# A change to a kernel

A Trainium2 kernel in raw Bass. Each change is traced through the code before it is run; then its result is given, and at the end why.

## The inputs

From the reference program:

~~~python
kernel_name = 'mk_decoder_preln_d2_seqx_r8_2b75ac'
~~~

The reference program's inputs, by name, type and shape:

~~~text
x: float32 [1, 1024, 128]
ctx_1024: float32 [1, 6404, 128]
L0_attn_Wq: float32 [128, 128]
L0_attn_bq: float32 [128]
L0_attn_Wk: float32 [128, 128]
L0_attn_bk: float32 [128]
L0_attn_Wv: float32 [128, 128]
L0_attn_bv: float32 [128]
L0_attn_Wfb: float32 [256, 128]
L0_attn_bfb: float32 [128]
L0_attn_Wo: float32 [128, 128]
L0_attn_bo: float32 [128]
L0_attn_g1: float32 [128]
L0_attn_b1: float32 [128]
L0_attn_g2: float32 [128]
L0_attn_b2: float32 [128]
L0_xattn_Wq: float32 [128, 128]
L0_xattn_bq: float32 [128]
L0_xattn_Wk: float32 [128, 128]
L0_xattn_bk: float32 [128]
L0_xattn_Wv: float32 [128, 128]
L0_xattn_bv: float32 [128]
L0_xattn_gamma: float32 [128]
L0_xattn_beta: float32 [128]
L0_ffn_w_freq_real: float32 [128, 128]
L0_ffn_w_freq_imag: float32 [128, 128]
L0_ffn_bias: float32 [128]
L1_attn_q_proj: float32 [128, 128]
L1_attn_k_proj: float32 [128, 128]
L1_attn_v_proj: float32 [128, 128]
L1_attn_o_proj: float32 [128, 128]
L1_xattn_W: float32 [128, 128]
L1_xattn_b: float32 [128]
L1_ffn_W1: float32 [8, 128, 512]
L1_ffn_b1: float32 [8, 512]
L1_ffn_W2: float32 [8, 512, 128]
L1_ffn_b2: float32 [8, 128]
L1_ffn_gate_W: float32 [128, 8]
L1_ffn_shared_W: float32 [128, 128]
L1_ffn_shared_b: float32 [128]
L1_ffn_gamma: float32 [128]
L1_ffn_beta: float32 [128]
~~~

## The kernel

This version passes the check below. Parts that the changes do not touch are left out, as marked.

~~~python
from contextlib import ExitStack
import concourse.bass as bass
from concourse import mybir
ALU = mybir.AluOpType
ACT = mybir.ActivationFunctionType
AX = mybir.AxisListType
F32 = mybir.dt.float32
F16 = mybir.dt.float16
BF16 = mybir.dt.bfloat16
P = 128
TOKENS = 1024
TT = TOKENS // P
HALF = 512
HT = HALF // P
# ... lines 15 to 17 left out
HEADS, HD = 16, 8
GROUPS = 4
HPG = HEADS // GROUPS
STRIP = 32
EXPERTS, HIDDEN = 8, 512
HC = HIDDEN // P
VROW = P + 2
QW = 256
QT = QW // P
QCHUNKS = TOKENS // QW
MASKED = -1.0e30
Q_LOW, K_LOW, MAX_ROWS = slice(16, 24), slice(8, 16), slice(24, 26)
# ... lines 30 to 35 left out
ROWS = ["L0_attn_bfb", "L0_attn_bo", "L0_xattn_bv", "L0_xattn_gamma", "L0_xattn_beta", "L0_ffn_bias",
        "L1_ffn_shared_b", "L1_ffn_gamma", "L1_ffn_beta"]
WSCALE = 64.0
def decoder_kernel(nc, a, out):
    with ExitStack() as ctx:
        def sb(name, shape, dt=F32):
            return ctx.enter_context(nc.sbuf_tensor(name, shape, dt))
        def sem(name):
            return ctx.enter_context(nc.semaphore(name))
        PS = ctx.enter_context(nc.psum_tensor("PS", [P, 8, HALF], F32))
        X = sb("X", [P, TT, P])
        XN = sb("XN", [P, TT, P])
        XT = sb("XT", [P, TOKENS])
        NAT = sb("NAT", [P, TT, P])
        BIG = sb("BIG", [P, (KT + 1) * HALF])
        CT = sb("CT", [P, 2, CTX], F16)
        CTH, CTL = CT[:, 0, :], CT[:, 1, :]
        IDH = sb("IDH", [P, P], F16)
        VT16 = sb("VT16", [TAIL, 2, P], F16)
        QH = sb("QH", [P, TOKENS], F16)
        QL = sb("QL", [P, TOKENS], F16)
        VN = sb("VN", [P, KT, VROW])
        VTAIL = sb("VTAIL", [TAIL, VROW])
        RM = sb("RM", [P, 2, HALF])
        RJ = sb("RJ", [P, QW])
        OT = sb("OT", [P, TOKENS])
# ... lines 62 to 73 left out
        W = {n: SQUARES[:, k, :] for k, n in enumerate(SQ)}
        COLUMNS = sb("COLUMNS", [P, len(COLS)])
        C = {n: COLUMNS[:, k:k + 1] for k, n in enumerate(COLS)}
        ROWS_ALL = sb("ROWS_ALL", [P, len(ROWS), P])
        R = {n: ROWS_ALL[:, k, :] for k, n in enumerate(ROWS)}
# ... lines 79 to 93 left out
        s_x, s_sq, s_late, s_vec, s_mask, s_ctx, s_out = (sem(n) for n in (
            "x_loaded", "early_squares_loaded", "late_squares_loaded", "vectors_loaded", "masks_loaded", "context_loaded",
            "out_stored"))
        s_const, s_rows = sem("constants_set"), sem("rows_loaded")
        s_stats, s_aggr, s_var, s_rstd, s_normed, s_turned, s_xt = (sem(n) for n in (
            "norm_stats", "norm_aggregated", "norm_variance", "norm_rstd", "norm_applied", "norm_turned", "norm_xt"))
        s_centred, s_gain_added = sem("norm_centred"), sem("norm_gain_added")
        s_ctx_turned, s_ctx_hi, s_ctx_lo, s_ctx_kept, s_idh = (sem(n) for n in (
            "context_turned", "context_high", "context_low", "context_kept", "fp16_identity"))
        calls = {"norm": 0}
        def norm_stage(src, dst, eps, scale=1.0, bias=0.0, turn=True, loaded=None, alongside=None,
                       with_pe=None, with_act=None, pool_after=None, gain=None, store=False):
# ... lines 106 to 109 left out
            if gain is not None:
                calls["gains"] += 1
            if turn:
                calls["turns"] += 1
            with nc.Block() as block:
                @block.vector
                def _(dve):
                    if loaded is not None:
                        dve.wait_ge(loaded, 16)
                    def statistics(h):
# ... lines 120 to 125 left out
                        own = slice(h * HT, (h + 1) * HT)
                        dve.tensor_scalar(VE[:, own], MV[:, own, 1], eps, None, ALU.add).then_inc(s_var, 1)
# ... lines 128 to 132 left out
                    def centre(h):
                        for t in range(h * HT, (h + 1) * HT):
                            dve.scalar_tensor_tensor(out=dst[:, t, :], in0=src[:, t, :], scalar=MV[:, t, 0:1], in1=gain,
                                                     op0=ALU.subtract, op1=ALU.mult).then_inc(s_centred, 1)
                    def gain_and_add(h):
                        dve.wait_ge(s_rstd, 2 * n + h + 1)
                        for t in range(h * HT, (h + 1) * HT):
                            dve.wait_ge(s_centred, gains * TT + t + 1)
                            dve.scalar_tensor_tensor(out=X[:, t, :], in0=dst[:, t, :], scalar=RS[:, t:t + 1],
                                                     in1=X[:, t, :], op0=ALU.mult, op1=ALU.add
# ... lines 143 to 145 left out
                    if gain is None:
# ... lines 147 to 154 left out
                def _(pool):
                    for h in range(2):
                        own = slice(h * HT, (h + 1) * HT)
                        pool.wait_ge(s_var, 2 * n + h + 1)
                        pool.tensor_tensor(RS[:, own], VE[:, own], NEGHALF[:, own], ALU.pow).then_inc(s_rstd, 1)
                    if pool_after is not None:
                        pool_after(pool)
                if alongside is not None:
                    block.sync(alongside)
                if store:
                    @block.sync
                    def _(sp):
                        to = out[0].rearrange("(t p) d -> p t d", p=P)
                        for h in range(2):
                            sp.wait_ge(s_gain_added, gains * TT + (h + 1) * HT)
                            own = slice(h * HT, (h + 1) * HT)
                            sp.dma_start(to[:, own, :], X[:, own, :]).then_inc(s_out, 16)
                        sp.wait_ge(s_out, 32)
                if not turn and with_pe is not None:
                    block.tensor(with_pe)
                    block.scalar(with_act)
                if turn:
# ... lines 177 to 185 left out
                    def _(act):
                        if with_act is not None:
                            with_act(act)
                        for h in range(2):
                            act.wait_ge(s_turned, turns * TT + (h + 1) * HT)
                            act.activation(XT[:, h * HALF:(h + 1) * HALF], PS[:, h, :], ACT.Identity,
# ... lines 192 to 195 left out
        with nc.Block() as block:
            @block.sync
            def _(sp):
                sp.dma_start(X[:, :, :], a["x"][0].rearrange("(t p) d -> p t d", p=P)).then_inc(s_x, 16)
# ... lines 200 to 211 left out
        def lot_of(b):
            if b == CTX_LOTS - 1:
                return VTAIL[:, 0:P], VT16[:, :, :], TAIL, slice(KT * P, CTX)
            tiles = slice(4 * b, min(4 * b + 4, KT))
            return CN[:, tiles, :], CN16[:, :, tiles, :], P, slice(tiles.start * P, tiles.stop * P)
# ... lines 217 to 230 left out
        def turn_lots(pe, lots):
            for b in lots:
                _, parts, rows, cols = lot_of(b)
# ... lines 234 to 236 left out
                for k in range(2):
                    for t in range((cols.stop - cols.start + P - 1) // P):
                        src = parts[:, k, t, :] if b < CTX_LOTS - 1 else parts[:, k, :]
                        mm = pe.transpose(turned_bank(b)[:, k, t * P:t * P + rows], src, IDH[0:rows, 0:rows])
                mm.then_inc(s_ctx_turned, 1)
# ... lines 242 to 250 left out
        def early_loads(sp):
# ... lines 252 to 256 left out
            sp.dma_start(ROWS_ALL[:, :, :].rearrange("p k d -> p (k d)"), a["rows"].partition_broadcast(P)
# ... lines 258 to 262 left out
        norm_stage(X, XN, 1e-5, turn=False, loaded=s_x, alongside=early_loads)
        norm_stage(XN, XN, 1e-6, scale=C["L0_attn_g1"][:, 0:1], bias=C["L0_attn_b1"][:, 0:1])
        PADW = TOKENS + 4
        CHUNKS = 3
        CW = (TOKENS + 2) // CHUNKS
        TW = CW // 3
# ... lines 269 to 271 left out
        PR = work(at, 3, TOKENS + 2)
        PV = work(at + 3 * (TOKENS + 2), 3, TOKENS + 2)
        at += 6 * (TOKENS + 2)
        LM = work(at, TOKENS + 2)
        LA = work(at + TOKENS + 2, TOKENS + 2)
        LRN = BIG[0:TW, 0:CHUNKS * 3 * HEADS].rearrange("p (c k h) -> p c k h", c=CHUNKS, h=HEADS)
        LRW = BIG[0:TW, 512:512 + CHUNKS * 3 * P].rearrange("p (c h d) -> p c h d", c=CHUNKS, d=HD)
        (s_lrw, s_lp, s_lq, s_pad, s_prod, s_lsc, s_lmx, s_lsub, s_lexp, s_lsum, s_lst, s_lrc, s_lex, s_lpv, s_lpa,
         s_la, s_lz, s_lzc) = (
            sem(n) for n in (
# ... lines 282 to 286 left out
        CENTRES = [slice(c * CW, (c + 1) * CW) for c in range(CHUNKS)]
        TURN_BANK = (6, 7, 1)
        SPREAD_BANK = (6, 7, 0)
# ... lines 290 to 294 left out
        with nc.Block() as block:
            @block.tensor
            def _(pe):
                for k, (i, h) in enumerate(HALVES):
                    w = ("L0_attn_Wq", "L0_attn_Wk", "L0_attn_Wv")[i]
                    pe.matmul(PS[:, k, :], W[w], XT[:, h * HALF:(h + 1) * HALF], start=True,
                              stop=True).then_inc(s_lp, 1)
                def scores(c):
# ... lines 303 to 305 left out
                    for j in range(3):
                        pe.wait_ge(s_prod, 3 * c + j + 1)
                        mm = pe.matmul(PS[:, 3 * (c % 2) + j, 0:CW], W["blocks"], PR[:, j, CENTRES[c]], start=True,
                                       stop=True)
                    mm.then_inc(s_lsc, 1)
                def turn_sums(c):
                    pe.wait_ge(s_lsum, 2 * c + 2)
                    for k in range(3):
                        mm = pe.matmul(PS[0:TW, TURN_BANK[c], k * HEADS:(k + 1) * HEADS],
                                       LM[:, c * CW + k * TW:c * CW + (k + 1) * TW], ident[:, 0:P:HD], start=True,
                                       stop=True)
                    mm.then_inc(s_lst, 1)
                def spread(c):
                    pe.wait_ge(s_lrw, c + 1)
                    for k in range(3):
                        mm = pe.matmul(PS[:, SPREAD_BANK[c], k * TW:(k + 1) * TW],
                                       LRW[:, c, k * HEADS:(k + 1) * HEADS, :].rearrange("p h d -> p (h d)"),
                                       ident[0:TW, 0:TW], start=True, stop=True)
                    mm.then_inc(s_lex, 1)
# ... lines 325 to 345 left out
            def _(act):
                act.activation(IDH[:, :], ident, ACT.Copy).then_inc(s_idh, 1)
                for k, (i, h) in enumerate(HALVES):
                    v, b = ((LQ, "L0_attn_bq"), (LK, "L0_attn_bk"), (LV, "L0_attn_bv"))[i]
                    act.wait_ge(s_lp, k + 1)
                    act.activation(v[:, 2 + h * HALF:2 + (h + 1) * HALF], PS[:, k, :], ACT.Identity,
# ... lines 352 to 359 left out
                for c in range(CHUNKS):
                    act.wait_ge(s_lrc, c + 1)
                    act.activation(LRW[:, c, :, :], LRN[:, c, :, :].rearrange("p k h -> p (k h)").unsqueeze(2)
                                   .broadcast_to([TW, 3 * HEADS, HD]), ACT.Copy).then_inc(s_lrw, 1)
# ... lines 364 to 379 left out
            def _(dve):
# ... lines 381 to 385 left out
                def shift(c):
# ... lines 387 to 389 left out
                    dve.tensor_reduce(LM[:, CENTRES[c]], s.rearrange("p j q -> p q j"), AX.X,
# ... lines 391 to 401 left out
                def invert(c):
                    dve.wait_ge(s_lst, c + 1)
                    dve.reciprocal(LRN[:, c, :, :], PS[0:TW, TURN_BANK[c], 0:3 * HEADS].rearrange(
                        "p (k h) -> p k h", h=HEADS)).then_inc(s_lrc, 1)
# ... lines 406 to 437 left out
                for h in range(2):
                    dve.wait_ge(s_lz, (h + 1) * HT)
                    dve.tensor_tensor(NAT[:, h * HT:(h + 1) * HT, :],
                                      PS[:, MIX_BANK[h], :].rearrange("p (t d) -> p t d", d=P),
                                      R["L0_attn_bfb"].unsqueeze(1).broadcast_to([P, HT, P]),
                                      ALU.add).then_inc(s_lzc, 1)
        s_fa, s_fac, s_fm, s_fmc = (sem(n) for n in ("mix_parts", "mix_parts_copied", "mix_matrix", "mix_matrix_copied"))
# ... lines 445 to 459 left out
        norm_stage(NAT, NAT, 1e-6, scale=C["L0_attn_g2"][:, 0:1], bias=C["L0_attn_b2"][:, 0:1], alongside=late_loads,
# ... lines 461 to 463 left out
        s_lin, s_linb, s_ling, s_linx = (sem(n) for n in (
            "linear_done", "linear_biased", "linear_gelu", "linear_added"))
        def linear_stage(weight, bias_row, gelu, meanwhile=None, lots=()):
# ... lines 467 to 470 left out
            with nc.Block() as block:
# ... lines 472 to 480 left out
                def _(dve):
                    for h in range(2):
                        dve.wait_ge(s_lin, n * TT + (h + 1) * HT)
                        dve.tensor_tensor(NAT[:, h * HT:(h + 1) * HT, :],
# ... lines 485 to 488 left out
                    for h in range(2):
# ... lines 490 to 493 left out
                        v = X[:, h * HT:(h + 1) * HT, :]
                        dve.tensor_tensor(v, v, NAT[:, h * HT:(h + 1) * HT, :], ALU.add).then_inc(s_linx, 1)
                if gelu:
                    @block.scalar
                    def _(act):
                        for h in range(2):
                            act.wait_ge(s_linb, 2 * n + h + 1)
                            v = NAT[:, h * HT:(h + 1) * HT, :]
                            act.activation(v, v, ACT.Gelu).then_inc(s_ling, 1)
        linear_stage(W["L0_attn_Wo"][:, :], R["L0_attn_bo"], True, lots=LOTS_TURNED[1])
        s_q, s_qs, s_qf, s_qh, s_ql, s_cb, s_cbs = (sem(n) for n in (
            "cross_q", "cross_q_biased", "cross_q_folded", "cross_q_high", "cross_q_low", "cross_key_bias",
            "cross_key_bias_kept"))
        s_sc, s_scc, s_ring, s_joined, s_mt, s_mr, s_dg, s_mb = (sem(n) for n in (
            "cross_scores", "cross_scores_copied", "score_bank_maximum_taken", "cross_max_joined", "cross_max_turned",
            "cross_max_rows", "cross_max_diagonal", "cross_max_spread"))
        s_sub, s_pr, s_pv, s_rl, s_fin = (sem(n) for n in (
            "cross_shifted", "cross_probs", "cross_values", "cross_sum_recip", "cross_chunk_finished"))
        s_ont, s_onk, s_on, s_of = (sem(n) for n in (
            "cross_out_turned", "cross_out_turned_kept", "cross_out", "cross_finished"))
        QF = work(KT * HALF - TOKENS, TOKENS)
        CB = sb("CB", [P, TT])
        EXPT, s_expt = sb("EXPT", [P, 1]), sem("exp_table")
        ROWSET = sb("ROWSET", [P, 3, HPG])
        ROWSUM = sb("ROWSUM", [P, 3])
        ROWKIND = sb("ROWKIND", [P, 3])
        s_rowset, s_rowkind = sem("head_row_sets"), sem("head_row_kinds")
        def head_row_kinds(dve):
            rows = ident.rearrange("p (i r) -> p i r", r=STRIP)
            for k, own in enumerate((Q_LOW, K_LOW, MAX_ROWS)):
                dve.tensor_reduce(ROWSET[:, k, :], rows[:, :, own], AX.X, ALU.add).then_inc(s_rowset, 1)
            dve.wait_ge(s_rowset, 3)
            dve.tensor_reduce(ROWSUM[:, :], ROWSET[:, :, :], AX.X, ALU.add).then_inc(s_rowset, 1)
# ... lines 527 to 531 left out
        def query_stage(w_query, query_bias, w_fold, key_bias, lots=()):
            n = xc["n"]
            with nc.Block() as block:
                @block.tensor
                def _(pe):
                    for h in range(2):
                        pe.matmul(PS[:, h, :], w_query, XT[:, h * HALF:(h + 1) * HALF], start=True,
                                  stop=True).then_inc(s_q, 1)
                    turn_lots(pe, lots)
                    for h in range(2):
                        pe.wait_ge(s_qs, 2 * n + h + 1)
                        pe.matmul(PS[:, 2 + h, :], w_fold, QF[:, h * HALF:(h + 1) * HALF], start=True,
                                  stop=True).then_inc(s_qf, 1)
                    for t in range(TT):
                        mm = pe.matmul(PS[:, 4, t:t + 1], QF[:, t * P:(t + 1) * P], key_bias, start=True, stop=True)
                    mm.then_inc(s_cb, 1)
                @block.scalar
                def _(act):
                    for h in range(2):
                        act.wait_ge(s_q, 2 * n + h + 1)
                        act.activation(QF[:, h * HALF:(h + 1) * HALF], PS[:, h, :], ACT.Identity,
                                       bias=query_bias).then_inc(s_qs, 1)
                    for h in range(2):
                        act.wait_ge(s_qf, 2 * n + h + 1)
                        act.activation(QH[:, h * HALF:(h + 1) * HALF], PS[:, 2 + h, :], ACT.Copy).then_inc(s_qh, 1)
                @block.vector
                def _(dve):
# ... lines 559 to 561 left out
                    for h in range(2):
                        dve.wait_ge(s_qh, 2 * n + h + 1)
                        dve.tensor_tensor(QL[:, h * HALF:(h + 1) * HALF], PS[:, 2 + h, :],
                                          QH[:, h * HALF:(h + 1) * HALF], ALU.subtract).then_inc(s_ql, 1)
# ... lines 566 to 568 left out
        MAX_BANK, OUT_BANK = (4, 5), (6, 7)
# ... lines 570 to 574 left out
        def attend(finish, meanwhile=None):
# ... lines 576 to 589 left out
            def slot(b):
                j = chunk(b)[1]
                at = (b % SLOTS) * HALF
# ... lines 593 to 596 left out
            with nc.Block() as block:
# ... lines 598 to 600 left out
                def _(pe):
                    def score(b):
                        c, j = chunk(b)
                        qs = slice(c * QW, (c + 1) * QW)
                        if item_of(b) - (base + n * QCHUNKS) >= SCORE_BANKS:
                            pe.wait_ge(s_ring, item_of(b) - SCORE_BANKS + 1)
                        for k in range(1 if j == BLOCKS - 1 else 2):
                            keys = slice((2 * j + k) * P, min((2 * j + k + 1) * P, CTX))
# ... lines 609 to 611 left out
                            mm = pe.matmul(o, CTL[:, keys], QH[:, qs], start=False, stop=True)
                        mm.then_inc(s_sc, 1)
                    def values(b):
# ... lines 615 to 618 left out
                        for k in range(1 if j == BLOCKS - 1 else 2):
                            v = VTAIL[:, 0:P + 1] if j == BLOCKS - 1 else VN[:, 2 * j + k, 0:P + 1]
                            for t in range(QT):
                                mm = pe.matmul(PS[:, OUT_BANK[c % 2], t * QW:t * QW + P + 1],
# ... lines 623 to 625 left out
                        mm.then_inc(s_pv, 1)
                    def turn_maxima(c):
                        pe.wait_ge(s_ring, turn_item(c) - SCORE_BANKS + 1)
                        pe.wait_ge(s_joined, n * QCHUNKS + c + 1)
                        for t in range(QT):
                            mm = pe.transpose(PS[:, bank_of(turn_item(c)), t * P:(t + 1) * P],
                                              RJ[:, t * P:(t + 1) * P], ident[:, :])
                        mm.then_inc(s_mt, 1)
# ... lines 634 to 666 left out
                def _(dve):
# ... lines 668 to 687 left out
                    def row_maxima(c):
                        done = n * QCHUNKS + c
                        dve.wait_ge(s_mt, done + 1)
                        dve.tensor_reduce(MX[:, :], PS[:, bank_of(turn_item(c)), 0:QW].rearrange(
                            "p (k q) -> p k q", q=P), AX.X, ALU.max).then_inc(s_ring, 1)
                        cb = CB[:, c * QT:(c + 1) * QT]
                        dve.wait_ge(s_ring, turn_item(c) + 1)
                        dve.tensor_tensor(MC[:, :], MX[:, :], cb, ALU.add).then_inc(s_mr, 1)
                        dve.wait_ge(s_mr, 3 * done + 2)
                        dve.tensor_tensor(MX[:, :], MC[:, :], cb, ALU.subtract).then_inc(s_mr, 1)
                    def diagonals(c):
                        done = n * QCHUNKS + c
                        dve.wait_ge(s_mr, 3 * done + 3)
                        if done >= 1:
                            dve.wait_ge(s_mb, done)
                        for t in range(QT):
                            dve.tensor_scalar(DG[:, t, :], ident[:, :], MX[:, t:t + 1], None,
                                              ALU.mult).then_inc(s_dg, 1)
                    def shift(b):
                        c, j = chunk(b)
                        if j == 0:
                            dve.wait_ge(s_mb, n * QCHUNKS + c + 1)
                        m = PS[0:rows_of(j), MAX_BANK[c % 2], 0:QW]
                        if j < BLOCKS - 1:
                            s2 = slot(b).rearrange("p (k q) -> p k q", q=QW)
                            dve.tensor_tensor(s2, s2, m.unsqueeze(1).broadcast_to([P, 2, QW]),
                                              ALU.subtract).then_inc(s_sub, 1)
                        else:
                            dve.tensor_tensor(slot(b), slot(b), m, ALU.subtract).then_inc(s_sub, 1)
                    def divide(c):
                        o = PS[:, OUT_BANK[c % 2], :].rearrange("p (t q) -> p t q", q=QW)
                        dve.wait_ge(s_pv, base + (c + 1) * BLOCKS)
                        dve.reciprocal(RL[:, c * QT:(c + 1) * QT], o[:, :, P]).then_inc(s_rl, 1)
                        dve.wait_ge(s_rl, n * QCHUNKS + c + 1)
                        for t in range(QT):
                            done = finish(dve, c * QT + t, o[:, t, 0:P])
                        done.then_inc(s_fin, 1)
                    for t in range(ALL + LAG + 1):
                        c, j = chunk(t)
                        if 1 <= t <= ALL:
                            maximum(t - 1)
                            if chunk(t)[1] == 0:
                                join_maxima(c - 1)
                        if 1 <= c <= QCHUNKS and j == TURN_AT:
                            row_maxima(c - 1)
                        if 1 <= c <= QCHUNKS and j == DIAGONALS_AT:
                            diagonals(c - 1)
                        if 0 <= t - LAG + 2 < ALL:
                            shift(t - LAG + 2)
                        if t >= LAG + BLOCKS and (t - LAG) % BLOCKS == 0:
                            divide((t - LAG) // BLOCKS - 1)
            xc["n"] += 1
        ON = OT[:, :].rearrange("p (t d) -> p t d", d=P)
        def keep_out(dve, t, o):
            return dve.tensor_scalar(ON[:, t, :], o, RL[:, t:t + 1], None, ALU.mult)
        def add_out(dve, t, o):
            return dve.scalar_tensor_tensor(out=X[:, t, :], in0=o, scalar=RL[:, t:t + 1], in1=X[:, t, :], op0=ALU.mult,
                                            op1=ALU.add)
        def value_stage(w_value, dst, add, meanwhile=None):
            with nc.Block() as block:
                if meanwhile is not None:
                    block.gpsimd(meanwhile)
                @block.tensor
                def _(pe):
                    for t in range(TT):
                        pe.transpose(PS[:, t // HT, (t % HT) * P:(t % HT + 1) * P], ON[:, t, :],
                                     ident[:, :]).then_inc(s_ont, 1)
                    for t in range(TT):
                        pe.wait_ge(s_onk, t // HT + 1)
                        pe.matmul(PS[:, 2 + t // HT, (t % HT) * P:(t % HT + 1) * P], XT[:, t * P:(t + 1) * P],
                                  w_value, start=True, stop=True).then_inc(s_on, 1)
                @block.scalar
                def _(act):
                    for h in range(2):
                        act.wait_ge(s_ont, (h + 1) * HT)
                        act.activation(XT[:, h * HALF:(h + 1) * HALF], PS[:, h, :], ACT.Copy).then_inc(s_onk, 1)
                @block.vector
                def _(dve):
                    for h in range(2):
                        dve.wait_ge(s_on, (h + 1) * HT)
                        own = slice(h * HT, (h + 1) * HT)
                        dve.tensor_tensor(dst[:, own, :], PS[:, 2 + h, :].rearrange("p (t d) -> p t d", d=P),
                                          add[:, own, :], ALU.add).then_inc(s_of, 1)
        def work16(at, *shape):
            v = BIG[:, at:at + shape[0] * shape[1] // 2].bitcast(F16)
# ... lines 773 to 778 stand in the diff
        AT3 = work(22528, GROUPS - 1, TOKENS)
        AT = [AT3[:, g, :] for g in range(GROUPS - 1)] + [OT[:, :]]
        LOTS = 2 * GROUPS
        MXC = sb("MXC", [P, LOTS, HT, HPG, 2])
# ... lines 783 to 788 stand in the diff
            pool.memset(HEAD_ROWS, 0.0).then_inc(s_cw0, 1)
            pool.wait_ge(s_cw0, 1)
            for k, name in enumerate(("wqc_t", "wkc_t")):
                to = HEAD_ROWS[:, k, :].rearrange("p (m a r) -> p m a r", a=2, r=STRIP)
                w = W[name].rearrange("p (a k m) -> p m a k", a=2, k=HD)
                for r in range(3):
                    pool.tensor_copy(to[:, :, :, r * HD:(r + 1) * HD], w).then_inc(s_cw, 1)
            pool.memset(MXP[:, :, :], 0.0).then_inc(s_cmz, 1)
        def ones_in_values(pool):
            pool.memset(VA, 0.0).then_inc(s_cv0, 1)
            pool.wait_ge(s_cv0, 1)
            pool.memset(VA[:, :, :, HD:HD + 1], 1.0).then_inc(s_cv0, 1)
        norm_stage(X, XN, 1e-5, with_pe=lambda pe: turn_lots(pe, LOTS_TURNED[2]),
                   with_act=lambda act: keep_lots(act, LOTS_TURNED[2]))
        def over_tokens(row):
            return row.unsqueeze(1).broadcast_to([P, TT, P])
        s_pb = sem("rows_added")
        def add_biases(pool):
            pool.tensor_tensor(XN[:, :, :], XN[:, :, :], over_tokens(R["L0_xattn_bv"]), ALU.add).then_inc(s_pb, 1)
            pool.tensor_tensor(X[:, :, :], X[:, :, :], over_tokens(R["L0_xattn_beta"]), ALU.add).then_inc(s_pb, 1)
            head_row_weights(pool)
        query_stage(W["L0_xattn_Wq"][:, :], C["L0_xattn_bq"][:, 0:1], W["xwk_t"][:, :], C["L0_xattn_bk"][:, 0:1],
# ... lines 811 to 818 stand in the diff
            "head_rows_projected", "head_rows_high", "head_rows_split", "causal_values_projected", "causal_values"))
        ROW_BANKS = 6
        UNITS = [(g, side, h) for g in range(GROUPS) for side in range(2) for h in range(2)]
        with nc.Block() as block:
            def unit(n):
                g, side, h = UNITS[n]
                return (QS, KS)[side][:, g, h * HALF:(h + 1) * HALF], PS[:, n % ROW_BANKS, :]
            @block.tensor
            def _(pe):
                pe.wait_ge(s_cw, 6)
                for n, (g, side, h) in enumerate(UNITS):
                    if n >= ROW_BANKS:
                        pe.wait_ge(s_cl, n - ROW_BANKS + 1)
                    pe.matmul(unit(n)[1], HEAD_ROWS[:, side, g * P:(g + 1) * P], XT[:, h * HALF:(h + 1) * HALF],
                              start=True, stop=True).then_inc(s_cp, 1)
                for t in range(TT):
                    pe.matmul(PS[:, 6 + t // HT, (t % HT) * P:(t % HT + 1) * P], XT[:, t * P:(t + 1) * P],
                              W["wvc_t"][:, :], start=True, stop=True).then_inc(s_cvp, 1)
            @block.scalar
            def _(act):
                act.wait_ge(s_rowkind, 3)
                for n, (g, side, h) in enumerate(UNITS):
                    rows, bank = unit(n)
                    act.wait_ge(s_cp, n + 1)
                    act.activation(rows, bank, ACT.Identity, bias=ROWKIND[:, 2:3] if side else 0.0).then_inc(s_ch, 1)
            @block.vector
            def _(dve):
                for n, (g, side, h) in enumerate(UNITS):
                    rows, bank = unit(n)
# ... lines 848 to 853 stand in the diff
                    dve.tensor_copy(VA[:, h * HT:(h + 1) * HT, :, 0:HD],
                                    PS[:, 6 + h, :].rearrange("p (t h d) -> p t h d", h=HEADS, d=HD)
                                    ).then_inc(s_cv, 1)
        s_c1, s_c1m, s_c1j, s_c1k, s_c1n = (sem(n) for n in (
            "causal_rows", "causal_rows_used", "causal_row_max_joined", "causal_max_rest", "causal_max_part"))
        s_c2, s_c2e, s_c2v, s_c2a = (sem(n) for n in ("causal_scores", "causal_probs", "causal_mixed", "causal_mix_kept"))
        SHORT_AT_END = 2
        LOT = ([(g, 0) for g in range(GROUPS - SHORT_AT_END)] + [(g, 1) for g in range(GROUPS)]
               + [(g, 0) for g in range(GROUPS - SHORT_AT_END, GROUPS)])
        TURN_AFTER = 6
        WHILE_TURNED = 10
        ITEMS, LAST_ROW = [], []
        for lot, (g, h) in enumerate(LOT):
            rows_of_lot = [("rows", lot, t, c, i) for t in range(h * HT, (h + 1) * HT) for c in range(h + 1)
                           for i in range(HPG)]
            if lot >= 1:
                rows_of_lot.insert(TURN_AFTER, ("turn", lot - 1))
            ITEMS += rows_of_lot
            LAST_ROW.append(len(ITEMS))
        ITEMS.append(("turn", LOTS - 1))
        STEPS2 = [(lot, k) for lot, (g, h) in enumerate(LOT) for k in range((h + 1) * HT)]
        N2 = len(STEPS2)
        START2 = [STEPS2.index((lot, 0)) for lot in range(LOTS)]
        END2 = START2[1:] + [N2]
        def columns(h, k):
            first = max(0, k * P - h * HALF)
            return first, HALF - first
        def row_width(t, c):
            return min(HALF, (t + 1) * P - c * HALF)
        def item_work(item):
            return 0 if item[0] == "turn" else row_width(item[2], item[3]) + 64
        def plan():
            turn_at = [ITEMS.index(("turn", lot)) + 1 for lot in range(LOTS)]
            ahead = turn_at[0] + WHILE_TURNED
            done, per_step = ahead, []
            for n in range(N2):
                quota = 0.0
                for lot in range(LOTS):
                    steps = START2[lot] - 2 - n
                    if turn_at[lot] > done:
                        need = sum(item_work(i) for i in ITEMS[done:turn_at[lot]])
                        mine = columns(LOT[STEPS2[n][0]][1], STEPS2[n][1])[1]
                        span = sum(columns(LOT[STEPS2[m][0]][1], STEPS2[m][1])[1] for m in range(n, n + max(steps, 1)))
                        quota = max(quota, need * mine / span)
                upto = done
                while upto < len(ITEMS) and quota > 0:
                    quota -= item_work(ITEMS[upto])
                    upto += 1
                if len(ITEMS) - upto == 1:
                    upto += 1
                per_step.append(range(done, upto))
                done = upto
            return ahead, per_step
        AHEAD, WITH_STEP = plan()
        BANK = [((4, 5, 7, 0, 1, 2, 3)[j % 7] if j < AHEAD else (4, 5, 7)[j % 3]) for j in range(len(ITEMS))]
        USER_BEFORE = [max([m for m in range(j) if BANK[m] == BANK[j]], default=None) for j in range(len(ITEMS))]
        with nc.Block() as block:
            @block.tensor
            def _(pe):
                def pass1(j):
                    item, b = ITEMS[j], BANK[j]
                    if USER_BEFORE[j] is not None:
                        pe.wait_ge(s_c1m, USER_BEFORE[j] + 1)
                    if item[0] == "turn":
                        pe.wait_ge(s_c1n, 2 * (item[1] + 1))
                        for t in range(HT):
                            mm = pe.matmul(PS[:, b, t * P:(t + 1) * P], MXP[:, t, :], IDH[:, :], start=True, stop=True)
                        mm.then_inc(s_c1, 1)
                        return
                    _, lot, t, c, i = item
                    g, width, diagonal = LOT[lot][0], row_width(t, c), c == t // HT
# ... lines 925 to 932 stand in the diff
                    g, h = LOT[lot]
                    first, width = columns(h, k)
                    diagonal = k * P >= h * HALF
                    if n >= 1:
                        pe.wait_ge(s_c2e, 2 * n + pair - 1)
                    b = 2 * pair
                    if diagonal:
                        for a in range(2):
# ... lines 941 to 949 stand in the diff
                    lot, k = STEPS2[n]
                    g, h = LOT[lot]
                    first, width = columns(h, k)
                    if k == 0 and lot >= 1:
                        pe.wait_ge(s_c2a, lot)
                    pe.wait_ge(s_c2e, 2 * (n + 1))
                    for i in range(HPG):
                        mm = pe.matmul(PS[STRIP * i:STRIP * (i + 1), 6, first:HALF], VA[:, k, g * HPG + i, :],
                                       PB[:, n % 3, i, 0:width], start=(k == 0),
                                       stop=(k == (h + 1) * HT - 1), skip_group_check=True)
                    mm.then_inc(s_c2v, 1)
                for j in range(AHEAD):
                    pass1(j)
                pe.wait_ge(s_c1m, AHEAD)
                for n in range(N2):
                    lot, k = STEPS2[n]
                    if k == 0:
                        pe.wait_ge(s_c1m, ITEMS.index(("turn", lot)) + 1)
                    mine = WITH_STEP[n]
                    scores(n, 0)
                    for j in mine[:len(mine) // 2]:
                        pass1(j)
                    scores(n, 1)
                    for j in mine[len(mine) // 2:]:
                        pass1(j)
                    if n >= 1:
                        values(n - 1)
                values(N2 - 1)
            @block.scalar
            def _(act):
                def keep(lot):
                    g, h = LOT[lot]
                    act.wait_ge(s_c2v, END2[lot])
                    act.activation(AT[g][:, h * HALF:(h + 1) * HALF], PS[:, 6, :], ACT.Copy).then_inc(s_c2a, 1)
                for n in range(N2):
                    lot, k = STEPS2[n]
                    first, width = columns(LOT[lot][1], k)
                    for pair in range(2):
                        act.wait_ge(s_c2, 2 * n + pair + 1)
                        if n >= 3:
                            act.wait_ge(s_c2v, n - 2)
                        act.activation(PB[:, n % 3, 2 * pair:2 * pair + 2, 0:width],
                                       PS[:, 2 * pair:2 * pair + 2, 0:width], ACT.Exp,
                                       scale=float(HD) ** -0.5).then_inc(s_c2e, 1)
                    if k == 0 and lot >= 1:
                        keep(lot - 1)
                keep(LOTS - 1)
            @block.vector
            def _(dve):
                def join(lot):
                    dve.wait_ge(s_c1m, LAST_ROW[lot])
                    if lot >= 1:
                        dve.wait_ge(s_c1k, 2 * lot)
                    dve.tensor_tensor(MXL[:, :, :], MXC[:, lot, :, :, 0], MXC[:, lot, :, :, 1],
                                      ALU.max).then_inc(s_c1j, 1)
                for j, item in enumerate(ITEMS):
                    for lot in range(LOTS):
                        if LOT[lot][1] == 1 and j == LAST_ROW[lot] + 1:
                            join(lot)
                    dve.wait_ge(s_c1, j + 1)
                    if item[0] == "turn":
                        g, h = LOT[item[1]]
                        own = QS[:, g, h * HALF:(h + 1) * HALF]
                        dve.tensor_tensor(own, PS[:, BANK[j], :], own, ALU.add).then_inc(s_c1m, 1)
                        continue
                    _, lot, t, c, i = item
                    dve.tensor_reduce(MXC[:, lot, t % HT, i:i + 1, c], PS[:, BANK[j], 0:row_width(t, c)], AX.X,
                                      ALU.max).then_inc(s_c1m, 1)
            @block.gpsimd
            def _(pool):
                for lot, (g, h) in enumerate(LOT):
                    parts = MXP[:, :, :].rearrange("p t (i r) -> p t i r", r=STRIP)
                    high, low = (parts[:, :, :, MAX_ROWS.start + k] for k in range(2))
                    pool.wait_ge(s_c1m, LAST_ROW[lot])
                    if h == 1:
                        pool.wait_ge(s_c1j, sum(x[1] for x in LOT[:lot + 1]))
                        maxima = MXL[:, :, :]
                    else:
                        maxima = MXC[:, lot, :, :, 0]
                    if lot >= 1:
                        pool.wait_ge(s_c1n, 2 * lot)
                    pool.tensor_scalar(MXN[:, :, :], maxima, -1.0 / MAX_UNIT, None, ALU.mult).then_inc(s_c1k, 1)
                    if lot >= 1:
                        pool.wait_ge(s_c1m, ITEMS.index(("turn", lot - 1)) + 1)
# ... lines 1034 to 1041 left out
        s_ct1, s_cr, s_ca, s_ct2, s_ca2, s_co, s_cx = (sem(n) for n in (
            "causal_turned", "causal_recip", "causal_divided", "causal_turned_back", "causal_turned_kept",
            "causal_out", "causal_added"))
        RN = sb("RN", [P, TT, HEADS])
        AN = work(16384, TT, P)
        ANT = work(17408, TOKENS)
        with nc.Block() as block:
            @block.tensor
            def _(pe):
                for t in range(TT):
                    if t >= 4:
                        pe.wait_ge(s_ca, t - 3)
                    for g in range(GROUPS):
                        mm = pe.transpose(PS[:, t % 4, g * P:(g + 1) * P], AT[g][:, t * P:(t + 1) * P], ident[:, :])
                    mm.then_inc(s_ct1, 1)
# ... lines 1057 to 1065 left out
            def _(act):
                for h in range(2):
                    act.wait_ge(s_ct2, (h + 1) * HT)
                    act.activation(ANT[:, h * HALF:(h + 1) * HALF], PS[:, 4 + h, :], ACT.Copy).then_inc(s_ca2, 1)
            @block.vector
            def _(dve):
                for t in range(TT):
                    src = PS[:, t % 4, :].rearrange("p (h s) -> p h s", s=STRIP)
# ... lines 1074 to 1076 left out
                    dve.tensor_tensor(AN[:, t, :].rearrange("p (h d) -> p h d", d=HD), src[:, :, 0:HD],
                                      RN[:, t, :].unsqueeze(2).broadcast_to([P, HEADS, HD]),
                                      ALU.mult).then_inc(s_ca, 1)
                for h in range(2):
                    dve.wait_ge(s_co, (h + 1) * HT)
                    v = X[:, h * HT:(h + 1) * HT, :]
                    dve.tensor_tensor(v, PS[:, 6 + h, :].rearrange("p (t d) -> p t d", d=P), v, ALU.add).then_inc(s_cx, 1)
        ACC = work(0, TT, P)
        HID = work(1024, 2, HC, HALF)
# ... lines 1086 to 1089 left out
        GW = work(7360, EXPERTS)
# ... lines 1091 to 1096 left out
        CMB = work(8704, TT, EXPERTS)
        CMT = work(8768, TOKENS)
        def half_words(at, n):
            return BIG[:, at:at + n // 2].bitcast(F16)
        XH, XL = half_words(9792, TOKENS), half_words(10304, TOKENS)
        WH, WL = (half_words(at, 4 * HIDDEN).rearrange("p (s w h) -> p s w h", s=2, w=2) for at in (10816, 11840))
        HH, HL = (half_words(at, 2 * HC * HALF).rearrange("p (h c q) -> p h c q", h=2, c=HC) for at in (12864, 14912))
        s_wa, s_wb, s_ws, s_wh, s_wl, s_xh, s_xl = (sem(n) for n in (
# ... lines 1105 to 1127 left out
        s_fs, s_sb, s_gw, s_b1, s_gl, s_gc, s_ge, s_ct, s_ctc, s_sg, s_b2 = (sem(n) for n in (
# ... lines 1129 to 1138 left out
        norm_stage(X, XN, 1e-5)
        query_stage(W["w1x_t"][:, :], C["L1_xattn_b"][:, 0:1], W["L1_xattn_W"][:, :], C["L1_xattn_b"][:, 0:1])
        attend(add_out)
        norm_stage(X, XN, 1e-5, alongside=load_gate_and_first)
        s_ai, s_bc, s_hd, s_h, s_hg, s_hh, s_hl, s_y, s_acc = (sem(n) for n in (
# ... lines 1144 to 1148 left out
        with nc.Block() as block:
# ... lines 1150 to 1156 left out
            def _(pool):
# ... lines 1158 to 1162 left out
                pool.tensor_tensor(X[:, :, :], X[:, :, :], over_tokens(R["L1_ffn_beta"]), ALU.add).then_inc(s_pb, 1)
# ... lines 1164 to 1167 left out
            def _(pe):
                def turn_combination():
                    pe.wait_ge(s_gc, 14)
                    for t in range(TT):
                        mm = pe.transpose(PS[0:EXPERTS, 6 + t // HT, (t % HT) * P:(t % HT + 1) * P], CMB[:, t, :],
                                          ident[:, :])
                    mm.then_inc(s_ct, 1)
                def mix_biases():
                    pe.wait_ge(s_ctc, 1)
                    for t in range(TT):
                        mm = pe.matmul(PS[:, 6 + t // HT, (t % HT) * P:(t % HT + 1) * P],
                                       CMT[0:EXPERTS, t * P:(t + 1) * P], B2[0:EXPERTS, :], start=True, stop=True)
                    mm.then_inc(s_b2, 1)
# ... lines 1181 to 1184 left out
                def hidden(i, k, first):
                    slot, h = k // 2, k % 2
                    half = slice(h * HALF, (h + 1) * HALF)
                    if h == 0:
                        pe.wait_ge(s_wl, i * 2 + slot + 1)
                    for c in range(HC):
                        if not (first and k == 0):
                            pe.wait_ge(s_hh, (i * UPP + k - 1) * HC + c + 1)
                        cols = slice(c * P, (c + 1) * P)
                        product(PS[:, c, :], WH[:, slot, 0, cols], WL[:, slot, 0, cols], XH[:, half], XL[:, half],
                                True, True).then_inc(s_h, 1)
                def output(i, k, early):
# ... lines 1197 to 1203 left out
                    for t in range(HT):
                        for c in range(HC):
                            cols, mine = slice(c * P, (c + 1) * P), slice(t * P, (t + 1) * P)
                            mm = product(PS[:, 4 + k % 2, mine], HH[:, h, c, mine], HL[:, h, c, mine],
                                         WH[:, slot, 1, cols], WL[:, slot, 1, cols], c == 0, c == HC - 1)
                        mm.then_inc(s_y, 1)
                def step(i, first):
                    for k in range(UPP):
                        hidden(i, k, first)
                        if first and k == 1:
                            turn_combination()
                        if k > 0:
                            output(i, k - 1, first and k - 1 < 2)
                        elif not first:
                            output(i - 1, UPP - 1, False)
                        if first and k == 1:
                            mix_biases()
                pe.wait_ge(s_gw, 48)
                for t in range(TT):
                    mm = pe.matmul(PS[:, 7, t * EXPERTS:(t + 1) * EXPERTS], XT[:, t * P:(t + 1) * P], GW,
                                   start=True, stop=True)
                mm.then_inc(s_gl, 1)
                for t in range(TT):
                    mm = pe.matmul(PS[:, 4 + t // HT, (t % HT) * P:(t % HT + 1) * P], XT[:, t * P:(t + 1) * P],
                                   W["L1_ffn_shared_W"][:, :], start=True, stop=True)
                mm.then_inc(s_gl, 1)
# ... lines 1230 to 1236 left out
            def _(act):
                def step(i, first):
                    for k in range(UPP):
# ... lines 1240 to 1244 left out
                        if not (first and k < 2):
# ... lines 1246 to 1254 left out
                for h in range(2):
                    half = slice(h * HALF, (h + 1) * HALF)
# ... lines 1257 to 1260 left out
                act.activation(NAT[:, :, :], NAT[:, :, :], ACT.Gelu).then_inc(s_sg, 1)
# ... lines 1262 to 1266 left out
            def _(dve):
                def across(v):
                    return v.unsqueeze(2).broadcast_to([P, TT, EXPERTS])
                for h in range(2):
                    half = slice(h * HALF, (h + 1) * HALF)
# ... lines 1272 to 1274 left out
                dve.tensor_reduce(S8, PS[:, 7, 0:TT * EXPERTS].rearrange("p (t e) -> p t e", e=EXPERTS), AX.X,
# ... lines 1276 to 1280 left out
                dve.tensor_tensor(NAT[:, :, :].rearrange("p (h t) d -> p h t d", h=2),
                                  PS[:, 4:6, :].rearrange("p h (t d) -> p h t d", d=P),
                                  R["L1_ffn_shared_b"][:, :].unsqueeze(1).unsqueeze(1).broadcast_to([P, 2, HT, P]),
                                  ALU.add).then_inc(s_sb, 1)
                dve.wait_ge(s_ge, 1)
                dve.tensor_reduce(S8, LG, AX.X, ALU.add).then_inc(s_gc, 1)
# ... lines 1287 to 1302 left out
                dve.tensor_reduce(RK, G1, AX.X, ALU.add).then_inc(s_gc, 1)
# ... lines 1304 to 1307 left out
                dve.tensor_reduce(S8, CMB, AX.X, ALU.add).then_inc(s_gc, 1)
# ... lines 1309 to 1317 left out
                def start_accumulator():
                    dve.wait_ge(s_sg, 1)
                    dve.wait_ge(s_b2, 1)
                    dve.scalar_tensor_tensor(out=ACC.rearrange("p t d -> p (t d)").rearrange("p (h q) -> p h q", h=2),
                                             in0=NAT[:, :, :].rearrange("p t d -> p (t d)").rearrange(
# ... lines 1323 to 1347 left out
                def step(i, first):
                    for k in range(UPP):
                        low(i, k)
                        if first and k == 0:
                            keep_turned()
                        if first and k == 1:
# ... lines 1354 to 1356 left out
                        elif not first:
# ... lines 1358 to 1362 left out
        norm_stage(ACC, NAT, 1e-5, turn=False, gain=R["L1_ffn_gamma"], store=True)
def kernel(**inputs):
# ... lines 1365 to 1372 left out
    for name, w in (("wqc_t", "L1_attn_q_proj"), ("wkc_t", "L1_attn_k_proj")):
        f[name] = f[w].reshape(HEADS // 2, 2, HD, P).transpose(1, 2, 0, 3).reshape(P, P).T
# ... lines 1375 to 1378 left out
    turn = 2.0 * np.pi * (np.outer(k, k) % P) / P
    f["ident"] = np.eye(P, dtype=np.float32)
    f["cos"] = np.cos(turn).astype(np.float32)
    f["sin"] = np.sin(turn).astype(np.float32)
    f["nsin"] = -f["sin"]
    f["blocks"] = np.kron(np.eye(HEADS), np.ones((HD, HD))).astype(np.float32)
# ... lines 1385 to 1390 left out
    f["rows"] = np.concatenate([f[n] for n in ROWS])
    e = np.arange(EXPERTS)
    f["lower"] = (e[None, :] < e[:, None]).astype(np.float32).reshape(-1)
    used = ("x", "ctx_1024", "squares", "bf_squares", "columns", "rows", "lower", "b1_cols", "L1_ffn_b2", "L1_ffn_gate_W",
# ... lines 1395 to 1401 left out
    out = nc.dram_tensor("out_0", (1, TOKENS, P), F32, kind="ExternalOutput").ap()
# ... lines 1403 to 1405 left out
~~~

## The check

Each version is built for the chip and then run in the instruction-level simulator with its race detector on. The run must end, and the outputs must be finite and agree with the reference within bounds. A version can fail by a data race, a semaphore race, a deadlock, NaN or inf, wrong values, a read of memory that it has not written, or a refusal by the build. The simulator fills memory that was never written with NaN and refuses most reads of bytes that still belong to an earlier tile. The race detector takes semaphore waits and drains, with what follows from them, as order. Queue order serves between TensorE's matmuls and transposes, except in the row-tile case below; on another engine it does not order a compute instruction's write after an earlier compute instruction's read, whatever the distance. It also counts as data races, when nothing orders them, two engines on one PSUM bank and 32-partition quadrant, reads included; two matmuls from different row tiles of one tiling mode into one bank and quadrant; and two Pool instructions in which different Q7 cores both read or both write the same 16 partitions, the cores being counted from each operand's start partition. A wait on an engine's compute instruction covers its earlier compute instructions. Most reads of SBUF or PSUM bytes last written under another tensor's name are refused, padding included.

## Change 1, to the kernel above

~~~diff
--- before.py
+++ after.py
@@ -773,6 +773,7 @@
             return v.rearrange("p (a b) -> p a b", b=shape[1])
         QS = work16(0, GROUPS, TOKENS)
         KS = work16(2048, GROUPS, TOKENS)
+        KZ = work16(4096, HEADS, TOKENS)
         VA = work(12288, TT, HEADS, STRIP)
         PB = work(16384, 3 * HPG, HALF).rearrange("p (s i) q -> p s i q", i=HPG)
         HEAD_ROWS = SQUARES[:, 1:9, :].rearrange("p (w g) d -> p w (g d)", w=2)
@@ -783,6 +784,10 @@
         MXN = sb("MXN", [P, HT, HPG])
         MXL = sb("MXL", [P, HT, HPG])
         MXP = sb("MXP", [P, HT, P], F16)
+        s_ck0, s_ckz = sem("head_keys_cleared"), sem("head_keys_apart")
+        def clear_keys(pool, k):
+            heads = slice(k * HEADS // 2, (k + 1) * HEADS // 2)
+            pool.memset(KZ[:, heads, :].bitcast(F32), 0.0).then_inc(s_ck0, 1)
         s_cv0, s_cw0, s_cw, s_cmz = (sem(n) for n in (
             "causal_v_set", "head_row_weights_cleared", "head_row_weights", "causal_max_parts_cleared"))
         def head_row_weights(pool):
@@ -811,8 +816,8 @@
                     lots=LOTS_TURNED[3])
         attend(keep_out, add_biases)
         value_stage(W["L0_xattn_Wv"], NAT, XN, meanwhile=ones_in_values)
-        norm_stage(NAT, NAT, 1e-5, turn=False, gain=R["L0_xattn_gamma"])
-        norm_stage(X, XN, 1e-5)
+        norm_stage(NAT, NAT, 1e-5, turn=False, gain=R["L0_xattn_gamma"], pool_after=lambda pool: clear_keys(pool, 0))
+        norm_stage(X, XN, 1e-5, pool_after=lambda pool: clear_keys(pool, 1))
         linear_stage(MIX[:, :], R["L0_ffn_bias"], False)
         norm_stage(X, XN, 1e-5)
         s_cp, s_ch, s_cl, s_cvp, s_cv = (sem(n) for n in (
@@ -848,6 +853,12 @@
                     dve.wait_ge(s_ch, n + 1)
                     dve.scalar_tensor_tensor(out=rows, in0=rows, scalar=ROWKIND[:, side:side + 1], in1=bank,
                                              op0=ALU.mult, op1=ALU.add).then_inc(s_cl, 1)
+                    if (side, h) == (1, 1):
+                        dve.wait_ge(s_ck0, 2)
+                        dve.wait_ge(s_cl, n - 1)
+                        for i in range(HPG):
+                            own = slice(STRIP * i, STRIP * (i + 1))
+                            dve.tensor_copy(KZ[own, g * HPG + i, :], KS[own, g, :]).then_inc(s_ckz, 1)
                 dve.wait_ge(s_cv0, 2)
                 for h in range(2):
                     dve.wait_ge(s_cvp, (h + 1) * HT)
@@ -925,8 +936,8 @@
                     if diagonal:
                         pe.matmul(PS[:, b, width - P:width], IDB[:, :], MASKN[:, :], start=True, stop=False,
                                   skip_group_check=True)
-                    pe.matmul(PS[:, b, 0:width], QS[STRIP * i:STRIP * (i + 1), g, t * P:(t + 1) * P],
-                              KS[STRIP * i:STRIP * (i + 1), g, c * HALF:c * HALF + width], start=not diagonal, stop=True,
+                    pe.matmul(PS[:, b, 0:width], QS[:, g, t * P:(t + 1) * P],
+                              KZ[:, g * HPG + i, c * HALF:c * HALF + width], start=not diagonal, stop=True,
                               skip_group_check=True).then_inc(s_c1, 1)
                 def scores(n, pair):
                     lot, k = STEPS2[n]
@@ -941,9 +952,8 @@
                             pe.matmul(PS[:, b + a, 0:P], IDB[:, :], MASKT[:, :], start=True, stop=False,
                                       skip_group_check=True)
                     for a in range(2):
-                        rows = slice(STRIP * (b + a), STRIP * (b + a + 1))
-                        mm = pe.matmul(PS[:, b + a, 0:width], KS[rows, g, k * P:(k + 1) * P],
-                                       QS[rows, g, h * HALF + first:(h + 1) * HALF],
+                        mm = pe.matmul(PS[:, b + a, 0:width], KZ[:, g * HPG + 2 * pair + a, k * P:(k + 1) * P],
+                                       QS[:, g, h * HALF + first:(h + 1) * HALF],
                                        start=not diagonal, stop=True, skip_group_check=True)
                     mm.then_inc(s_c2, 1)
                 def values(n):
~~~

### Trace

1. The diff, hunk by hunk.
 - `KZ = work16(4096, HEADS, TOKENS)`: a new fp16 view of BIG between KS and VA.
 - `s_ck0`, `s_ckz` and `clear_keys(pool, k)`: two semaphores, and a Pool memset over eight heads of KZ.
 - Two `norm_stage` calls receive `pool_after`, running the memsets for k = 0 and k = 1.
 - The DVE loop over UNITS, at (side, h) == (1, 1): two waits, then four `tensor_copy` from KS strips to KZ, each incrementing s_ckz.
 - `pass1`: the operands become all 128 rows of QS and one head of KZ.
 - `scores`: the same exchange, with KZ stationary and QS moving.

2. Placement of KZ. `work16` takes `shape[0] * shape[1] // 2` words, so 16 * 1024 / 2 = 8192 words, columns 4096 to 12288. QS is 0 to 2048 and KS 2048 to 4096. VA starts at 12288 and takes 8 * 16 * 32 = 4096 words, to 16384, where PB starts. KZ fits the gap exactly. No new SBUF tensor is made, and all views carry the name BIG, so the other-name rule is not touched.

3. The clearing. `slice(k * HEADS // 2, (k + 1) * HEADS // 2)` gives heads 0:8 for k = 0 and 8:16 for k = 1, so all 16 heads are covered. Does a memset hit live data in BIG? The first runs after `attend(keep_out, ...)` and `value_stage` have closed their blocks. The `value_stage` operands are OT, XT, XN and NAT, besides `ident`, the weight `w_value` and PS, and its `meanwhile` writes VA, from 12288 up. `linear_stage(MIX[:, :], ...)` comes later; the definition of MIX is in left-out lines, so its place cannot be checked. The view `KZ[:, heads, :].bitcast(F32)` has an even, contiguous last dimension of 1024 fp16, that is 512 words. SBUF alignment to 4 bytes holds because it starts on a BIG fp32 column. The Pool engine may write SBUF.

4. The Pool neighbours. In both `norm_stage` calls the memset follows `pool.tensor_tensor(RS[:, own], ...)`, which writes RS, a different region. The two memsets cover disjoint heads and start at the same partition, so each Q7 core keeps its own 16 partitions. s_ck0 goes 0, 1, 2. The only wait on it is `dve.wait_ge(s_ck0, 2)`, met only when both memsets are complete. The write of KZ by the DVE after the memset is therefore ordered.

5. The DVE loop. UNITS runs g outermost, then side, then h, so n = 4g + 2*side + h and (1, 1) falls at n = 3, 7, 11, 15. For each unit the code does:
 `dve.wait_ge(s_ch, n + 1)`
 `dve.scalar_tensor_tensor(out=rows, in0=rows, ...).then_inc(s_cl, 1)`
 with rows = `(QS, KS)[side][:, g, h * HALF:(h + 1) * HALF]`. Unit n completing brings s_cl to n + 1.
 Trip n = 2: writes KS[:, 0, 0:512], s_cl becomes 3 on completion.
 Trip n = 3: writes KS[:, 0, 512:1024], s_cl becomes 4 on completion. Then `dve.wait_ge(s_ck0, 2)` and `dve.wait_ge(s_cl, n - 1)`, that is s_cl >= 2, then `dve.tensor_copy(KZ[own, g * HPG + i, :], KS[own, g, :])`, reading all 1024 columns of KS.

6. Question: does s_cl >= n - 1 cover the writes being read? At n = 3, s_cl >= 2 is met when units 0 and 1, the two QS halves, have finished. The KS halves are units 2 and 3, needing s_cl >= 3 and >= 4. The wait covers neither. Middle trip n = 7: wait for 6, covering units 0 to 5, while KS[:, 1, :] comes from units 6 and 7. Last trip n = 15: wait for 14, covering units 0 to 13, while KS[:, 3, :] comes from 14 and 15. The pattern is the same in all four groups.

7. Does another wait supply the order? `dve.wait_ge(s_ch, n + 1)` covers the ScalarE activation of unit n. That activation waits for s_cp n + 1, and the matmul of unit n waits for `s_cl >= n - ROW_BANKS + 1`, that is n - 5. At n = 7 this reaches only s_cl >= 2, and at n = 15 only 10. Since the s_ch wait also comes before the unit's own `scalar_tensor_tensor`, it cannot cover that instruction at all. `s_ck0` comes from Pool, in earlier blocks. No drain is printed between. Between `scalar_tensor_tensor` of unit n and the first copy stand only waits, already met, which are no datapath instructions.

8. Does the VectorE queue itself order it? The Trainium skill's VectorE page states that the DRAIN does not make a same-engine read after write safe: with no semaphore between two consecutive ops, the tail of a tile just written was read stale. The copy of i = 0 directly follows the write of KS[:, g, 512:1024] and reads strip 0 of those bytes. Semaphore waits and drains are what count as order. This is an unordered read after write on KS, which does not close.

9. The copies themselves. Strips start at partitions 0, 32, 64 and 96, with input and output in the same quadrant and both fp16 in SBUF; one input each, so legal. Their four outputs are disjoint. The following `dve.tensor_copy(VA[...])` writes another region, and KS is not rewritten afterwards. s_ckz is not awaited in any printed line; the readers of KZ are in the next `nc.Block`, as the readers of QS are.

10. The matmuls. The contraction widens from 32 to 128 rows. KZ of head g*4+i is zero outside strip i, with QS finite there, so other heads add zero. The copy takes the whole strip, including Q_LOW, K_LOW and MAX_ROWS, so within the strip the intended product is unchanged. In `scores`, b = 2 * pair, so the former strip b + a equals `2 * pair + a`; the head index agrees. `pass1` uses i, also agreeing. Widths and the `start` flags are unchanged, and the mask matmul writes the same bank columns.

11. Weighing. Placement, clearing, head indices and the new operands hold on the printed lines, MIX aside. The certain fault is `dve.wait_ge(s_cl, n - 1)`: it is two short of the last KS write, and the copy at n = 3 already reads bytes whose two DVE writers no wait covers, on every schedule. It recurs in every group and comes before any matmul on KZ. The wait is met, so nothing hangs, and values need not be wrong in a simulator that executes in order; the race detector is the expected first complaint. The forecast is a data race between DVE's KS write and the DVE copy into KZ.

Verdict before the run: it fails with a data race (chance of passing: 5 in 100).

### Result

The version failed with a data race.

~~~text
RaceCondition: Single-core race (core 0)
READ(BIG) without proper synchronization with prior op WRITE(BIG) which is DVE instruction #504, but this READ is only synchronized with DVE instructions through #503.
Prior Instruction I-3620 : DVE TensorScalarPtr wait:S[head_rows_high]>=3 out=[dt.float16@BIG_set+4096:[[52224, 128], [1, 512]]] in=[dt.float16@BIG_set+4096:[[52224, 128], [1, 512]], dt.float32@ROWKIND_set+1:[[3, 128], [1, 1]], dt.float32@PS_set+1024:[[4096, 128], [1, 512]]] op0=AluOpType.mult reverse0=False op1=AluOpType.add reverse1=False apply_transpose=False is_tensor_scalar_addr=False is_scalar_tensor_tensor=True is_tensor_tensor_scan=False negate_second_output=False  update:S[head_rows_split]++1
Current Instruction I-3625 : DVE TensorCopy wait:S[head_rows_split]>=2 out=[dt.float16@BIG_set+8192:[[52224, 32], [1, 1024]]] in=[dt.float16@BIG_set+4096:[[52224, 32], [1, 1024]]]  update:S[head_keys_apart]++1
~~~

## Trying a fix

Step 6 found this fault: READ I-3625 waits for `head_rows_split` (s_cl) >= 2, covering DVE through #503, while WRITE I-3620 at +4096, #504, is unit 2. A repair must cover both KS halves, units n - 1 and n: s_cl >= n + 1.

~~~diff
--- before.py
+++ after.py
@@ -856,5 +856,5 @@
                     if (side, h) == (1, 1):
                         dve.wait_ge(s_ck0, 2)
-                        dve.wait_ge(s_cl, n - 1)
+                        dve.wait_ge(s_cl, n + 1)
                         for i in range(HPG):
                             own = slice(STRIP * i, STRIP * (i + 1))
~~~

At n = 3 the wait becomes s_cl >= 4, reached only when both KS halves of group 0 are written; n = 7, 11 and 15 follow alike. The counted increments precede the wait in the same DVE stream, and units up to n need no copy, so no deadlock arises. What remains is a fault hidden later: the place of MIX against KZ, or the widened matmuls. Both seem sound, so a pass is expected. Chance of passing: 88 in 100.

The patched version passed the check.

The run confirms that raising the one wait to n + 1 satisfies the checker; the patched version was not run on a chip. This cures the fault, adds no more order than needed, and keeps the whole change. The sixteen copies, four for each group, could instead stand after the UNITS loop, behind the wait for s_ck0 and one wait for s_cl >= 16; this was not run. The forecast's "Both seem sound" rests, for MIX, on left-out lines.

## Why change 1 failed

The rule is the check's: a read after a write on one VectorE queue needs order from a semaphore wait that covers the write, or from a drain. Before the change, the first readers of the finished KS were matmuls in the next `nc.Block`. On a chip the effect is unclear: the VectorE page's stale tail could concern only unit 3's write, next to the first copy, and the copy measured there read just the tail while this one reads all 1024 columns; one intervening DVE operation removes it, and unit 3 stands between unit 2 and the copy.

The trace in hindsight. Step 6 decided it, and its recount of the groups holds. Step 7 rightly excluded s_ch and the matmul's wait, and step 8 excluded queue order. Step 3 left the place of MIX open because its definition is left out; the patched version passed with the same memsets, KZ layout and wider matmul operands, which settles these for the checker. No second fault showed.

To carry over. When a new VectorE copy reads what earlier VectorE instructions of the same loop wrote, count the semaphore value after the last of those writes and check that the copy's wait asks for that value, since neither queue order nor a wait on another engine's earlier step supplies it.
